# A change to a kernel

A Trainium2 kernel in Tile. Each change is traced through the code before it is run; then its result is given, and at the end why.

## The inputs

From the reference program:

~~~python
kernel_name = 'mk_gnn_preln_d1_gnn_r8_bad59f'
def setup_inputs(seed: int=0):
    np.random.seed(seed)
    _w = jnp.asarray
    def _rec_inputs():
        import jax
        import jax.numpy as jnp
        _gk = jax.random.key(seed)
        x = -0.0003713 + 1 * jax.random.normal(jax.random.fold_in(_gk, 1), (12500, 256), jnp.float32)
        src = jax.random.randint(jax.random.fold_in(_gk, 2), (200000,), 0, 12500, jnp.int32)
        dst = jnp.minimum((12500 * jax.random.uniform(jax.random.fold_in(_gk, 3), (200000,)) ** 2.0).astype(jnp.int32), 99999)
        _o = jnp.argsort(dst, stable=True)
        src = src[_o]
        dst = dst[_o]
        return (x, src, dst)
    x, src, dst = _rec_inputs()
    def _L0_gnn_setup():
        import jax, jax.numpy as jnp
        import numpy as np
        N, HID, HEADS = (6250, 256, 8)
        D = HID // HEADS
        E = 100000
        def _gnn_layer(x, edge_index, Wq, bq, Wk, bk, Wv, bv, Wskip, bskip, gamma, beta):
            n = x.shape[0]
            src, dst = (edge_index[0], edge_index[1])
            q = (x @ Wq + bq).reshape(n, HEADS, D)
            k = (x @ Wk + bk).reshape(n, HEADS, D)
            v = (x @ Wv + bv).reshape(n, HEADS, D)
            logits = jnp.einsum('ehd,ehd->eh', q[dst], k[src]) / jnp.sqrt(jnp.float32(D))
            seg_max = jax.ops.segment_max(logits, dst, num_segments=n)
            expv = jnp.exp(logits - seg_max[dst])
            denom = jax.ops.segment_sum(expv, dst, num_segments=n)
            attn = expv / denom[dst]
            agg = jax.ops.segment_sum(attn[:, :, None] * v[src], dst, num_segments=n)
            out = agg.reshape(n, HID) + (x @ Wskip + bskip)
            h = jax.nn.gelu(out, approximate=False)
            y = x + h
            mu = jnp.mean(y, axis=-1, keepdims=True)
            var = jnp.var(y, axis=-1, keepdims=True)
            return (y - mu) / jnp.sqrt(var + 1e-05) * gamma + beta
        key = jax.random.key(seed)
        ks = jax.random.split(key, 12)
        s = 0.02
        x = jax.random.normal(ks[0], (N, HID), dtype=jnp.float32)
        edge_index = jax.random.randint(ks[1], (2, E), 0, N, dtype=jnp.int64)
        Wq = jax.random.normal(ks[2], (HID, HID), dtype=jnp.float32) * s
        bq = jnp.zeros((HID,), dtype=jnp.float32)
        Wk = jax.random.normal(ks[3], (HID, HID), dtype=jnp.float32) * s
        bk = jnp.zeros((HID,), dtype=jnp.float32)
        Wv = jax.random.normal(ks[4], (HID, HID), dtype=jnp.float32) * s
        bv = jnp.zeros((HID,), dtype=jnp.float32)
        Wskip = jax.random.normal(ks[5], (HID, HID), dtype=jnp.float32) * s
        bskip = jnp.zeros((HID,), dtype=jnp.float32)
        gamma = jnp.ones((HID,), dtype=jnp.float32)
        beta = jnp.zeros((HID,), dtype=jnp.float32)
        return {'x': x, 'edge_index': edge_index, 'Wq': Wq, 'bq': bq, 'Wk': Wk, 'bk': bk, 'Wv': Wv, 'bv': bv, 'Wskip': Wskip, 'bskip': bskip, 'gamma': gamma, 'beta': beta}
    _L0_gnn_all = _L0_gnn_setup()
    _L0_gnn_in = {k: v for k, v in _L0_gnn_all.items() if k in ('Wq', 'bq', 'Wk', 'bk', 'Wv', 'bv', 'Wskip', 'bskip', 'gamma', 'beta')}
    del _L0_gnn_all
    return {'x': x, 'src': src, 'dst': dst, 'L0_gnn_Wq': _L0_gnn_in['Wq'], 'L0_gnn_bq': _L0_gnn_in['bq'], 'L0_gnn_Wk': _L0_gnn_in['Wk'], 'L0_gnn_bk': _L0_gnn_in['bk'], 'L0_gnn_Wv': _L0_gnn_in['Wv'], 'L0_gnn_bv': _L0_gnn_in['bv'], 'L0_gnn_Wskip': _L0_gnn_in['Wskip'], 'L0_gnn_bskip': _L0_gnn_in['bskip'], 'L0_gnn_gamma': _L0_gnn_in['gamma'], 'L0_gnn_beta': _L0_gnn_in['beta']}
~~~

## The kernel

This version passes the check below. Parts that the changes do not touch are left out, as marked.

~~~python
import math
from contextlib import ExitStack
import concourse.bass as bass
import concourse.tile as tile
from concourse import mybir
from concourse._compat import with_exitstack
from concourse.bass import ds
from concourse.masks import make_identity
F32 = mybir.dt.float32
F32R = mybir.dt.float32r
BF16 = mybir.dt.bfloat16
I32 = mybir.dt.int32
AF = mybir.ActivationFunctionType
OP = mybir.AluOpType
# ... lines 15 to 18 left out
P = 128
HEADS = 8
# ... lines 21 to 24 left out
K = 3
CH = K * P
WN = 64
NARROW = {0: 0, 2: 32, 1: 64, 3: 96}
# ... lines 29 to 35 left out
QT = 6
IN_RANGE = "every node's number in the tables made on the chip is clamped to the list of nodes"
@with_exitstack
def gnn_kernel(ctx: ExitStack, tc: tile.TileContext, x, src, dst, Wq, bq, Wk, bk, Wv, bv,
               Wskip, bskip, gamma, beta, out):
    nc = tc.nc
    N, HID = x.shape
    E = src.shape[0]
    D = HID // HEADS
    KC = HID // P
    SUMS = HEADS * (D + 1)
    KV = 2 * HID
    NBLK = N // P + 1
    NP = NBLK * P
    NB = next(n for n in (7, 6, 5, 4, 3, 2, 1) if NBLK % n == 0)
    assert HID % P == 0 and NP + P <= OFF and NBLK <= P and N > P
    dram = ctx.enter_context(tc.tile_pool(name="dram", bufs=1, space=DRAM))
    consts = ctx.enter_context(tc.tile_pool(name="consts", bufs=1))
    h_tab = dram.tile([NP, HID], F32, name="h_tab")
    kv_tab = dram.tile([NP, KV], F32, name="kv_tab")
    q_pc = dram.tile([2 * (NP + WN), HID], F32, name="q_pc")
    ident = consts.tile([P, P], F32, name="ident")
    make_identity(nc, ident)
    w_s = consts.tile([P, KC, HID], F32, name="w_s")
# ... lines 60 to 71 left out
    def pieces(b3, b, scale):
        with tc.tile_pool(name="pcs", bufs=1) as pool:
# ... lines 74 to 79 left out
            nc.vector.tensor_scalar(left[:, 0, :], left[:, 0, :], scale, None, op0=OP.mult)
# ... lines 81 to 86 left out
            nc.vector.tensor_scalar(left[:, 0, :], t[:, 0, :], own[:, 1:2], None, op0=OP.mult)
            for i in (1, 2):
                nc.vector.tensor_scalar(own[:, 1:2], own[:, 0:1], float(i), None,
                                        op0=OP.is_equal)
                nc.vector.scalar_tensor_tensor(left[:, 0, :], t[:, i, :], own[:, 1:2],
                                               left[:, 0, :], op0=OP.mult, op1=OP.add)
            for i in range(2):
                nc.vector.tensor_copy(b3[:, i, :], left[:, 0, :])
    def transposed(pool, psum, h):
        ps = psum.tile([P, KC, P], F32, name="ps_t")
        for c in range(KC):
            nc.tensor.transpose(ps[:, c, :], h[:, c * P:(c + 1) * P], ident)
        hT = pool.tile([P, KC, P], F32, name="hT")
# ... lines 100 to 110 left out
    def project():
# ... lines 112 to 119 left out
        with tc.tile_pool(name="proj_c", bufs=1) as cpool, \
                tc.tile_pool(name="proj", bufs=2) as pool, \
                tc.tile_pool(name="proj_ps", bufs=2, space=PSUM) as psum:
# ... lines 123 to 136 left out
            w_kv = cpool.tile([P, KC, 2 * HID], F32, name="w_kv")
            b_kv = cpool.tile([P, 2 * HID], F32, name="b_kv")
            w_q = cpool.tile([P, KC, HID], F32, name="w_q")
# ... lines 140 to 142 left out
            x_in.append(load(starts[1], sizes[1]))
# ... lines 144 to 147 left out
            def prepare(g):
                nonlocal last
                n = sizes[g]
                if g + 2 < len(sizes):
                    x_in.append(load(starts[g + 2], sizes[g + 2]))
# ... lines 153 to 167 left out
                last = nc.vector.scalar_tensor_tensor(nr[:, :, 0], mv[:, :, 0], -1.0, nr[:, :, 1],
                                                      op0=OP.mult, op1=OP.mult)
# ... lines 170 to 176 left out
            nc.vector.tensor_scalar(w_q, w_q, qscale, None, op0=OP.mult)
            for g, (b0, n) in enumerate(zip(starts, sizes)):
# ... lines 179 to 182 left out
                if g == 3:
# ... lines 184 to 190 left out
                    behind(nc.scalar.dma_start(q_pc[2 * NP:, :], zero), products[-1])
# ... lines 192 to 194 left out
                for b in range(n):
                    hT, turned = transposed(pool, psum, h[:, b, :])
                    ps_kv = psum.tile([P, 2 * HID], F32, name="ps_kv", bufs=3)
                    for c in range(KC):
                        ins = nc.tensor.matmul(ps_kv, hT[:, c, :], w_kv[:, c, :], start=c == 0,
                                               stop=c == KC - 1)
                    products.append(ins)
# ... lines 202 to 204 left out
                    for c in range(KC):
                        ins = nc.tensor.matmul(ps_q, hT[:, c, :], w_q[:, c, :], start=False,
                                               stop=c == KC - 1)
                    products.append(ins)
# ... lines 209 to 214 left out
                nc.sync.dma_start(q_pc[2 * b0 * P:2 * (b0 + n) * P, :]
# ... lines 216 to 220 left out
    def queries(q_tab):
        with tc.tile_pool(name="qry", bufs=2) as pool:
            for b in range(NBLK):
                t = pool.tile([P, 2, HID], F32, name="q_in")
                nc.sync.dma_start(t, q_pc[2 * b * P:2 * (b + 1) * P, :]
# ... lines 226 to 229 left out
    def finish(pool, psum, n, xt, sums, weights, h, b_s, bet, o):
# ... lines 231 to 233 left out
        nc.vector.tensor_mul(o.rearrange("p b (h d) -> p b h d", h=HEADS), sums,
                             den[:, :, :, None].to_broadcast([P, n, HEADS, D]))
        nc.gpsimd.tensor_add(o, o, b_s[:, None, :].to_broadcast([P, n, HID]))
        for b in range(n):
            hT, _ = transposed(pool, psum, h[:, b, :])
            ps = psum.tile([P, HID], F32, name="ps_s")
            for c in range(KC):
                nc.tensor.matmul(ps, hT[:, c, :], w_s[:, c, :], start=c == 0, stop=c == KC - 1)
            nc.vector.tensor_tensor(o[:, b, :], ps, o[:, b, :], op=OP.add)
        nc.scalar.activation(o, o, AF.Gelu)
# ... lines 244 to 248 left out
        nc.vector.scalar_tensor_tensor(nm, mean, -1.0, rstd, op0=OP.mult, op1=OP.mult)
# ... lines 250 to 269 left out
    near = pl.tile([6 * S, QT * P], BF16, name="near")
# ... lines 271 to 273 left out
    with tc.tile_pool(name="pln", bufs=1) as pool, tc.tile_pool(name="pln_e", bufs=1) as ep, \
            tc.tile_pool(name="pln_ps", bufs=1, space=PSUM) as psum:
        products = project()
        make_plan(tc, pool, ep, psum, src, dst, N, LEN, NST, SLACK, NT, dram, ident, flag,
# ... lines 278 to 280 left out
    with tc.If(fits > 0) as branch:
        table = dram.tile([S, NT, SUMS], F32, name="table")
        walk_streams(tc, N, HID, NST, KL, many, ident, idx, d0_row, slot_row, near, near_n, e_tab, pen_tab,
                     h_tab, kv_tab, q_pc, table, x, out, w_s, one_row, b_s3, b_o3, gam, eps)
    with branch.Else():
# ... lines 286 to 288 left out
        walk_partitions(tc, src, dst, N, NP, HID, ident, flag, q_tab, kv_tab, gtab, dram)
        with tc.tile_pool(name="gfin", bufs=2) as pool, \
                tc.tile_pool(name="gfin_c", bufs=1) as cpool, \
                tc.tile_pool(name="gfin_ps", bufs=2, space=PSUM) as psum:
# ... lines 293 to 296 left out
            for b0 in range(0, NBLK, NB):
                xt = pool.tile([P, NB, HID], F32, name="x_f")
                sums = pool.tile([P, NB, SUMS], F32, name="sums")
# ... lines 300 to 309 left out
                for t, tab, w in ((sums, gtab, SUMS), (h, h_tab, HID)):
                    nc.sync.dma_start(t, tab[b0 * P:(b0 + NB) * P, :w]
                                      .rearrange("(b p) d -> p b d", p=P))
                s4 = sums.rearrange("p b (h d) -> p b h d", h=HEADS)
# ... lines 314 to 340 left out
def make_plan(tc, pool, ep, psum, src, dst, N, LEN, NST, SLACK, NT, dram, ident, flag, idx, d0_row,
# ... lines 342 to 385 left out
    step = pool.tile([NST, 1], F32, name="step")
    nc.gpsimd.iota(step, pattern=[[0, 1]], base=0, channel_multiplier=STEP,
                   allow_small_or_imprecise_dtypes=True)
    at = pool.tile([NST, S], F32, name="at_f")
    nc.vector.tensor_scalar(at, begin[:, :S], step, None, op0=OP.add)
    at_i = pool.tile([NST, S], I32, name="at_i")
    nc.vector.tensor_copy(at_i, at)
    lim = pool.tile([NST, S], F32, name="lim")
    nc.vector.tensor_sub(lim, begin[:, 1:], at)
# ... lines 395 to 404 left out
    for s in range(S):
        ps = psum.tile([P, K, NST], F32, name="ps_i")
        for j in range(K):
            ins = nc.tensor.transpose(ps[:, j, :], sf[:, s, j * P:(j + 1) * P],
                                      ident[:NST, :NST])
# ... lines 410 to 429 left out
    line = pool.tile([1, 2, S], F32, name="line")
# ... lines 431 to 445 left out
    F = NST * S
# ... lines 447 to 455 left out
    nc.vector.tensor_scalar(lead, lead, -1.0, float(P - 1), op0=OP.mult, op1=OP.add)
# ... lines 457 to 461 left out
    nc.vector.tensor_scalar(full, done, float(P), None, op0=OP.is_ge)
# ... lines 463 to 470 left out
    one = pool.tile([1, F], F32, name="one", tag="ge_t")
    nc.vector.memset(one, 1.0)
    gvu = ep.tile([1, 3, F], F32, name="gvu", tag="hd")
    nc.vector.tensor_tensor_scan(gvu[:, 0], one, more_b, 0.0, op0=OP.mult, op1=OP.add)
    nc.vector.tensor_sub(done, done, gvu[:, 0])
    nc.vector.tensor_sub(lead, nn[:, :S], lead)
    nc.vector.scalar_tensor_tensor(gvu[:, 1].rearrange("o (t s) -> o t s", s=S), done3, float(P),
                                   lead[:, None, :].to_broadcast([1, NST, S]), op0=OP.mult,
# ... lines 479 to 497 left out
    for i in (1, 2):
        nc.vector.scalar_tensor_tensor(tmp, num, k[:, 2:3], wide[:, i], op0=OP.is_equal,
                                       op1=OP.mult)
# ... lines 501 to 507 left out
    nc.vector.scalar_tensor_tensor(k[:, 3:4], k[:, 0:1], float(P), k[:, 3:4], op0=OP.mult,
# ... lines 509 to 511 left out
    nc.vector.scalar_tensor_tensor(k[:, 6:7], k[:, 6:7], float(NT), k[:, 5:6], op0=OP.mult,
                                   op1=OP.add)
    ps = psum.tile([1, 3, P], F32, name="ps_w")
    for i in range(3):
        nc.tensor.transpose(ps[:, i, :], k[:, 5 + i:6 + i], ident)
# ... lines 517 to 522 left out
    nc.vector.tensor_scalar(due, due, FIN_RATE, None, op0=OP.mult)
# ... lines 524 to 529 left out
    slot = pool.tile([NST, CH], F32, name="slot_n")
    nc.gpsimd.iota(slot, pattern=[[1, CH]], base=0, channel_multiplier=0,
                   allow_small_or_imprecise_dtypes=True)
# ... lines 533 to 546 left out
    nc.vector.tensor_scalar(real, real, -PAD, PAD, op0=OP.mult, op1=OP.add)
# ... lines 548 to 553 left out
    nc.vector.tensor_scalar(pen[:, :, 1:CH], pen[:, :, 1:CH], BIG, -BIG, op0=OP.mult,
# ... lines 555 to 576 left out
    ps = psum.tile([2, P], F32, name="ps_w")
    nc.tensor.transpose(ps, worst, ident)
# ... lines 579 to 581 left out
    nc.tensor.transpose(ps1, both, ident[:2, :2])
# ... lines 583 to 590 left out
    nc.vector.tensor_scalar(flag[:, 0:1], w2[:, 5:6], -1.0, 1.0, op0=OP.mult, op1=OP.add)
def make_near(tc, near, near_n, late):
    nc = tc.nc
    with tc.tile_pool(name="near", bufs=1) as pool:
# ... lines 595 to 609 left out
                 (near_n[:, P:], 4, 4, WN, 1, -1)]
        for out, count, first, w, twice, base in parts:
            cols = count * w * twice
            n = pool.tile([6 * S, 2 * P], F32, name="near_m")[:, :cols]
            grp = pool.tile([6 * S, 2 * P], F32, name="near_g")[:, :cols]
            iota(n, [[0, count], [1, w], [0, twice]], base)
            if base and w == WNN:
                for s, at in NARROW.items():
                    iota(grp[:, at:at + WNN], [[0, WNN]], s)
            else:
                iota(grp, [[1, count], [0, w * twice]], first)
            low = pool.tile([6 * S, 2 * P], F32, name="near_l")[:, :cols]
            low_i = pool.tile([6 * S, 2 * P], I32, name="near_i")[:, :cols]
            sq = pool.tile([6 * S, 2 * P], F32, name="near_s")[:, :cols]
            nc.vector.tensor_mul(sq, n, n)
            nc.vector.tensor_copy(low_i, sq)
            nc.vector.tensor_scalar(low_i, low_i, 127, None, op0=OP.bitwise_and)
            nc.vector.tensor_copy(low, low_i)
            nc.vector.tensor_sub(sq, sq, low)
            nc.vector.tensor_scalar(n, n, -2.0, None, op0=OP.mult)
            acc = n
            nc.vector.tensor_scalar(acc, n, pick[:, 2:3], pick[:, 0:1], op0=OP.mult, op1=OP.add)
            nc.vector.tensor_scalar(acc, acc, pick[:, 1:2], None, op0=OP.add)
            for r, t in ((3, sq), (4, low)):
                nc.vector.scalar_tensor_tensor(acc, t, pick[:, r:r + 1], acc, op0=OP.mult,
                                               op1=OP.add)
            nc.vector.tensor_scalar(grp, grp, pf[:, 0:1], None, op0=OP.is_equal)
            nc.vector.tensor_mul(out, acc, grp)
            if base:
                ends = pool.tile([6 * S, 1], F32, name="near_e")
                nc.vector.tensor_sub(ends, pick[:, 3:4], pick[:, 5:6])
                nc.vector.tensor_scalar(out[:, ::w], grp[:, ::w], ends, None, op0=OP.mult)
def walk_streams(tc, N, HID, NST, KL, many, ident, idx, d0_row, slot_row, near, near_n, e_tab, pen_tab, h_tab,
                 kv_tab, q_pc, table, x, out, w_s, one_row, b_s3, b_o3, gam, eps):
    nc = tc.nc
    KV = kv_tab.shape[1]
    SUMS = HID + HEADS
    D = HID // HEADS
    SH = S * HEADS
    KC = HID // P
    NT = table.shape[1]
    NPAIR = slot_row.shape[1]
    tab = table.rearrange("s n d -> (s n) d")
    latest = {}
    def keep(ins):
        before = latest.get(ins.ins.engine)
        if before is not None:
            tc.add_manual_dep(ins.ins, before, mybir.DependencyInfo(
                mybir.DependencyClass.NoSync, mybir.DependencyReason.DATA), reason="kept order")
        latest[ins.ins.engine] = ins.ins.name
        return ins
    def loaded(a, most):
        return nc.values_load_multi_w_load_instructions(
            a, engines=[SP], min_val=0, max_val=most,
            skip_runtime_bounds_check_because=IN_RANGE)[1]
    class Pair:
        own, depth = "", 2
        def __init__(self, pool, m, ps_h, ps_o, keep):
            self.pool, self.m, self.ps_h, self.ps_o, self.keep = pool, m, ps_h, ps_o, keep
        def places(self):
# ... lines 670 to 679 stand in the diff
            rows = loaded(slot_row[0:1, self.m, 2:4], S * NT - P)
            for b, (node, row) in enumerate(zip(nodes, rows)):
                self.keep(nc.sync.dma_start(self.sums[:, b, :], tab[ds(row, P), :]))
                self.keep(nc.sync.dma_start(self.x[:, b, :], x[ds(node, P), :]))
                self.keep(nc.sync.dma_start(self.h[:, b, :], h_tab[ds(node, P), :]))
        def divisors(self):
            self.den = self.pool.tile([P, 2, HEADS], F32, name="den")
            self.keep(nc.vector.tensor_scalar(self.den, self.sums[:, :, :HEADS], 1e-30, None,
                                              op0=OP.max))
            self.keep(nc.vector.reciprocal(self.den, self.den))
        def turn(self):
            ps = self.ps_h()
            for b in range(2):
                for c in range(KC):
                    self.keep(nc.tensor.transpose(ps[:, b, c, :], self.h[:, b, c * P:(c + 1) * P],
                                                  ident))
            self.hT = self.pool.tile([P, 2, KC, P], F32, name="hT", bufs=1)
            self.keep(nc.scalar.copy(self.hT, ps))
        def divide(self):
            self.keep(nc.vector.tensor_mul(
                self.o.rearrange("p b (h d) -> p b h d", h=HEADS),
                self.sums[:, :, HEADS:].rearrange("p b (h d) -> p b h d", h=HEADS),
                self.den[:, :, :, None].to_broadcast([P, 2, HEADS, D])))
        def skip(self):
            self.ps = self.ps_o()
            self.keep(nc.tensor.matmul(self.ps, one_row, b_s3, start=True, stop=False,
                                       skip_group_check=True))
# ... lines 707 to 719 stand in the diff
            self.mv = self.pool.tile([P, 2, 2], F32, name="mv" + self.own, bufs=self.depth)
            for b in range(2):
                self.keep(nc.vector.bn_stats(st[:, b, :], self.g[:, b, :]))
            for b in range(2):
                self.keep(nc.vector.bn_aggr(self.mv[:, b, :], st[:, b, :]))
        def root(self):
            self.rstd = self.pool.tile([P, 2], F32, name="rstd" + self.own, bufs=self.depth)
            self.keep(nc.scalar.activation(self.rstd, self.mv[:, :, 1], AF.Sqrt, bias=eps))
        def factors(self):
            self.nm = self.pool.tile([P, 2], F32, name="nm" + self.own, bufs=self.depth)
            self.keep(nc.vector.reciprocal(self.rstd, self.rstd))
            self.keep(nc.vector.scalar_tensor_tensor(self.nm, self.mv[:, :, 0], -1.0, self.rstd,
                                                     op0=OP.mult, op1=OP.mult))
        def normal(self):
            for b in range(2):
                self.keep(nc.scalar.activation(self.g[:, b, :], self.g[:, b, :], AF.Identity,
                                               scale=self.rstd[:, b:b + 1],
                                               bias=self.nm[:, b:b + 1]))
        def shifted(self):
            self.xb = hot_ps.tile([P, 2, HID], F32, name="ps_hot")
            self.keep(nc.tensor.matmul(self.xb, one_row, b_o3, start=True, stop=False,
                                       skip_group_check=True))
            for b in range(2):
                self.keep(nc.tensor.matmul(self.xb[:, b, :], ident, self.x[:, b, :], start=False,
                                           stop=True, skip_group_check=True))
        def scale(self):
            self.keep(nc.vector.tensor_mul(self.g, self.g,
                                           gam[:, None, :].to_broadcast([P, 2, HID])))
            self.keep(nc.vector.tensor_add(self.y, self.g, self.xb))
        def store(self, b):
            if b == 0 and not self.own:
                self.nodes = loaded(slot_row[0:1, self.m, 0:2], N - P)
            self.keep(nc.sync.dma_start(out[ds(self.nodes[b], P), :], self.y[:, b, :]))
    class Last(Pair):
        own, depth = "_l", 4
        def __init__(self, pool, m, room, ps_h, ps_o, keep):
            Pair.__init__(self, pool, m, ps_h, ps_o, keep)
            self.room = room
        def places(self):
            room = self.room
            self.sums = room[:, :2 * SUMS].rearrange("p (b d) -> p b d", b=2)
            self.x = room[:, 2 * SUMS:2 * SUMS + 2 * HID].rearrange("p (b d) -> p b d", b=2)
            self.h = room[:, 2 * SUMS + 2 * HID:2 * SUMS + 4 * HID].rearrange(
                "p (b d) -> p b d", b=2)
            self.o = self.g = self.sums[:, :, HEADS:]
            self.y = self.x
        def fetch_rows(self):
            self.places()
            self.nodes = loaded(slot_row[0:1, self.m, 0:2], N - P)
            for b, node in enumerate(self.nodes):
                self.keep(nc.sync.dma_start(self.x[:, b, :], x[ds(node, P), :]))
                self.keep(nc.sync.dma_start(self.h[:, b, :], h_tab[ds(node, P), :]))
        def find_sums(self):
            self.rows = loaded(slot_row[0:1, self.m, 2:4], S * NT - P)
        def fetch_sums(self):
            for b, row in enumerate(self.rows):
                self.keep(nc.sync.dma_start(self.sums[:, b, :], tab[ds(row, P), :]))
    rest = []
    with ExitStack() as es:
        def pool_of(name, bufs, **kw):
            return es.enter_context(tc.tile_pool(name=name, bufs=bufs, **kw))
        one = pool_of("wk1", 1)
        gath = pool_of("gath", 6)
        early = pool_of("early", 3)
        hold = pool_of("hold", 2)
        hot = pool_of("hot", 2)
        work = pool_of("work", 2)
        fin = pool_of("fin", 2)
        qe_ps = pool_of("qe_ps", 2, space=PSUM)
        hot_ps = pool_of("hot_ps", 2, space=PSUM)
        xt_ps = pool_of("xt_ps", 1, space=PSUM)
        ag_ps = pool_of("ag_ps", 1, space=PSUM)
        ones = one.tile([P, 1], F32, name="ones")
        nc.vector.memset(ones, 1.0)
        low0 = one.tile([SH, 1], F32, name="low0")
        nc.vector.memset(low0, -BIG)
        wden = []
        for i in range(2):
            t = one.tile([P, S, HEADS], F32, name=f"wden{i}")
            nc.vector.memset(t, 1.0)
            wden.append(t)
        def nodes(c):
            return loaded(d0_row[0:1, c * S:(c + 1) * S], N - 1)
        dummy = one.tile([1, 2], F32, name="dummy")
        nc.vector.memset(dummy, 1.0)
        def table_of(function):
            keep(nc.scalar.activation(dummy[:, 1:2], dummy[:, 0:1], function))
        def tiles_of(c):
            return KL if c == NST - 1 else K
        step = [dict() for _ in range(NST + 3)]
        def where(s):
            return (0, NARROW[s], WNN) if s in NARROW else (s // 2 - 1, s % 2 * WN, WN)
        def prefetch(c):
            g = step[c]
            g["et"] = early.tile([6 * S, CH], BF16, name="et")
            keep(nc.sync.dma_start(g["et"], e_tab[c]))
        def penalties(c):
            g = step[c]
            g["pen"] = early.tile([P, CH + 1], F32, name="pen", bufs=2)
            keep(nc.sync.dma_start(g["pen"], bass.AP(
                tensor=pen_tab.tensor, offset=pen_tab.offset + c * 2 * S * (CH + 1),
# ... lines 821 to 831 stand in the diff
                nc.gpsimd.indirect_dma_start(
                    out=t[:, s, :], out_offset=None, in_=kv_tab[:, :],
                    in_offset=bass.IndirectOffsetOnAxis(ap=idx[:, s, j, c:c + 1], axis=0))
            step[c].setdefault("kv", []).append(t)
        def gather_next(c, j):
            if c + 2 < NST and j < tiles_of(c + 2):
                gather(c + 2, j)
        def hot_e(c, i):
            if i == 0:
                step[c]["to_e"] = hot.tile([P, QT, CH], F32R, name="to_e")
            ps = hot_ps.tile([P, S * WN], F32, name="ps_hot")
            keep(nc.tensor.matmul(ps[:, :CH], near[:, i * P:(i + 1) * P], step[c]["et"],
                                  start=True, stop=True))
            keep(nc.scalar.activation(step[c]["to_e"][:, i, :], ps[:, :CH], AF.Relu, scale=-1.0,
                                      bias=ones))
        def hot_n(c, j):
            n = near_n.shape[1]
            if j == 0:
                step[c]["to_n"] = hot.tile([P, K, n], F32, name="to_n", bufs=1)
            ps = hot_ps.tile([P, S * WN], F32, name="ps_hot")[:, :n]
            keep(nc.tensor.matmul(ps, step[c]["et"][:, j * P:(j + 1) * P], near_n, start=True,
                                  stop=True))
            keep(nc.scalar.activation(step[c]["to_n"][:, j, :], ps, AF.Relu, scale=-1.0,
                                      bias=ones))
        def spread(c, j, half):
# ... lines 857 to 873 stand in the diff
                g["L"] = work.tile([P, K, SH], F32, name="L")
            keep(nc.vector.tensor_reduce(g["L"][:, j, :].rearrange("p (s h) -> p s h", s=S),
                                         g["kv"][j][:, :, :HID].rearrange(
                                             "p s (h d) -> p s h d", h=HEADS),
                                         AX.X, OP.add))
        def turn(c, j):
            g = step[c]
            if j == 0:
                g["xt"] = xt_ps.tile([P, 512], F32, name="ps_x")
            keep(nc.tensor.transpose(g["xt"][:SH, j * P:(j + 1) * P], g["L"][:, j, :], ident))
            if j == 0:
                keep(nc.scalar.copy(g["xt"][:SH, 0:1],
                                    low0 if c == 0 else step[c - 1]["M"][:, CH - 1:]))
        def maxima(c):
            g = step[c]
            n = tiles_of(c) * P
            X, R, pen = g["xt"][:SH, :n], g["xt"][SH:, :n], g["pen"]
            M = g["M"] = work.tile([SH, CH], F32, name="M")[:, :n]
            W = g["W"] = work.tile([SH, CH], F32, name="W", bufs=1)[:, :n]
            keep(nc.vector.tensor_tensor_scan(R, pen[:SH, :n], X, -BIG, op0=OP.add, op1=OP.max))
            keep(nc.vector.tensor_tensor_scan(mirrored(M, 0, n), mirrored(pen[SH:, :], 1, n),
                                              mirrored(R, 0, n), -BIG, op0=OP.add, op1=OP.max))
            keep(nc.vector.tensor_tensor(W, X, M, op=OP.subtract))
            keep(nc.scalar.activation(W, W, AF.Exp))
        def turn_back(c):
            g = step[c]
            n = tiles_of(c)
            ps = g["xt"][:, :K * SH].rearrange("p (k n) -> p k n", k=K)
            for j in range(n):
                keep(nc.tensor.transpose(ps[:, j, :], g["W"][:, j * P:(j + 1) * P],
                                         ident[:SH, :SH]))
            g["w"] = work.tile([P, K, SH], F32, name="w", bufs=1)
            keep(nc.scalar.copy(g["w"][:, :n, :], ps[:, :n, :]))
        def weights(c):
            g = step[c]
            g["vw"] = [work.tile([P, S, SUMS], F32, name="vw", bufs=K) for _ in range(K)]
            keep(nc.scalar.copy(wden[c % 2][0:1], g["kv"][0][0:1, :, HID - HEADS:HID]))
            for j in range(1, tiles_of(c)):
                keep(nc.scalar.copy(g["vw"][j][:, :, :HEADS],
                                    g["w"][:, j, :].rearrange("p (s h) -> p s h", s=S)))
        def weigh(c, j):
            g = step[c]
            t = g["vw"][j]
            wj = g["w"][:, j, :].rearrange("p (s h) -> p s h", s=S)
            keep(nc.vector.tensor_tensor(
                t[:, :, HEADS:].rearrange("p s (h d) -> p s h d", h=HEADS),
                wj[:, :, :, None].to_broadcast([P, S, HEADS, D]),
                g["kv"][j][:, :, HID:].rearrange("p s (h d) -> p s h d", h=HEADS), op=OP.mult))
            if j == 0:
                keep(nc.vector.tensor_tensor(t[:, :, :HEADS], wj, wden[c % 2], op=OP.mult))
        def add_up(c, i, tiles=range(K)):
            g = step[c]
            streams = [s for s in range(S) if where(s)[0] == i]
            if tiles[0] == 0:
                g["ps", i] = (hot_ps.tile([P, 2 * HID], F32, name="ps_hot")
                              if i == 1 or i == 2 and c > NST - 3 else
                              ag_ps.tile([P, 2 * HID], F32, name="ps_a"))[:, :SUMS]
            ps = g["ps", i]
            for j in tiles:
                for s in streams:
                    _, at, w = where(s)
                    keep(nc.tensor.matmul(ps[at:at + w, :],
                                          g["to_n"][:, j, i * P + at:i * P + at + w],
                                          g["vw"][j][:, s, :], start=j == 0,
                                          stop=j == tiles_of(c) - 1, skip_group_check=True))
            if tiles[-1] < tiles_of(c) - 1:
                return
            if i == 0:
                g["sums"] = work.tile([P, 3, SUMS], F32, name="sums_w", bufs=1)
                g["nodes"] = nodes(c)
            keep(nc.scalar.copy(g["sums"][:, i, :], ps))
            if c + 1 < NST:
                for s in streams:
                    at = where(s)[1]
                    keep(nc.scalar.copy(step[c + 1]["kv"][0][0:1, s, HID - HEADS:],
                                        ps[at:at + 1, :]))
            for s in streams:
                _, at, w = where(s)
                keep(nc.sync.dma_start(table[s, ds(g["nodes"][s], USED[w]), :],
                                       g["sums"][at + 1:at + 1 + USED[w], i, :]))
        due = {}
        for m in range(NPAIR):
            due.setdefault(min(NST, FIN_FIRST + m * FIN_RATE // 32), []).append(m)
# ... lines 957 to 971 left out
        for i in range(QT):
            hot_e(0, i)
        for half in range(2):
            spread(0, 0, half)
        for i in range(QT):
            hot_e(1, i)
        for j in range(K - 1):
            for half in range(2):
                times(0, j, half)
                spread(0, j + 1, half)
            total(0, j)
            if j == 0:
                nc.vector.memset(step[0]["kv"][0][0:1, :, HID - HEADS:], 0.0)
# ... lines 985 to 987 left out
        def room(i):
            if i % 2 == 0:
                room.tile = gath.tile([P, S, KV], F32, name="kv").rearrange("p s d -> p (s d)")
            half = S * KV // 2
            return room.tile[:, i % 2 * half:i % 2 * half + half]
        def bank(i):
            def get():
                if i % 2 == 0:
                    banks[i // 2] = qe_ps.tile([P, 2, 2, HID], F32, name="ps_qe")
                return banks[i // 2][:, i % 2]
            return get
        def last(i):
            if i < len(rest):
                lasts.append(Last(fin, rest[i], room(i),
                                  lambda: hot_ps.tile([P, 2, KC, P], F32, name="ps_hot"),
                                  bank(i), keep))
                lasts[i].fetch_rows()
        pair = before = None
        for c in range(NST - 1):
            pair_next = None
            if c in due:
                pair_next = Pair(fin, due[c][0],
                                 lambda: hot_ps.tile([P, 2, KC, P], F32, name="ps_hot"),
                                 lambda: ag_ps.tile([P, 2 * HID], F32, name="ps_a").rearrange(
                                     "p (b d) -> p b d", b=2),
                                 keep)
            if c + 2 < NST:
                windows(c + 2)
            for half in range(2):
                times(c, K - 1, half)
                spread(c + 1, 0, half)
            total(c, K - 1)
            turn(c, K - 1)
            if c:
                weigh(c - 1, K - 1)
                gather_next(c - 1, K - 1)
            if before:
                before.factors()
                before.normal()
            if c:
                add_up(c - 1, 0, range(K - 1, K))
                add_up(c - 1, 1)
            maxima(c)
            if c:
                add_up(c - 1, 2)
            turn_back(c)
            for j in range(K):
                hot_n(c, j)
            weights(c)
            if before:
                before.shifted()
                before.scale()
                before.store(0)
            if pair:
                pair.turn()
                pair.divisors()
                pair.skip()
            for half in range(2):
                times(c + 1, 0, half)
                spread(c + 1, 1, half)
            total(c + 1, 0)
            weigh(c, 0)
            gather_next(c, 0)
            if pair:
                table_of(AF.Gelu)
                pair.divide()
            if pair_next:
                pair_next.fetch()
            if before:
                before.store(1)
            if c == NST - 2:
                for i in range(4):
                    last(i)
            if pair:
                pair.add()
            if pair:
                pair.gelu()
            turn(c + 1, 0)
            if c + 2 < NST:
                for i in range(QT // 2):
                    hot_e(c + 2, i)
            for half in range(2):
                times(c + 1, 1, half)
                if tiles_of(c + 1) == K:
                    spread(c + 1, K - 1, half)
            if c + 2 < NST:
                for i in range(QT // 2, QT):
                    hot_e(c + 2, i)
            total(c + 1, 1)
            turn(c + 1, 1)
            weigh(c, 1)
            gather_next(c, 1)
            add_up(c, 0, range(K - 1))
            if c + 2 < NST:
                penalties(c + 2)
            if c + 3 < NST:
                prefetch(c + 3)
            if c == NST - 2:
                weigh(c, K - 1)
                add_up(c, 0, range(K - 1, K))
                add_up(c, 1)
                if pair_next:
                    pair_next.turn()
                    pair_next.skip()
            if pair:
                table_of(AF.Sqrt)
                pair.stats()
                pair.root()
                table_of(AF.Exp)
            if c == NST - 2:
                add_up(c, 2)
            before, pair = pair, pair_next
            if c > 1:
                step[c - 2] = None
        c = NST - 1
        for j in range(tiles_of(c)):
            if tiles_of(c) == K and j < 2:
                times(c, K - 1, j)
            hot_n(c, j)
            if tiles_of(c) == K and j == 1:
                total(c, K - 1)
        if tiles_of(c) == K:
            turn(c, K - 1)
        maxima(c)
        if pair:
            table_of(AF.Gelu)
            pair.divisors()
            pair.divide()
        if before:
            before.factors()
        turn_back(c)
        weights(c)
        weigh(c, 0)
# ... lines 1121 to 1123 left out
        if before:
            before.normal()
            before.shifted()
# ... lines 1127 to 1139 left out
        if before:
            before.scale()
        for p in lasts:
            p.fetch_sums()
        if pair:
# ... lines 1145 to 1150 left out
            table_of(AF.Gelu)
# ... lines 1152 to 1154 left out
        for p in (before, pair):
            if p:
                p.store(0)
                p.store(1)
# ... lines 1159 to 1164 left out
        for i in range(len(lasts) + 2):
# ... lines 1166 to 1172 left out
            if i > 1:
                lasts[i - 2].scale()
                lasts[i - 2].store(0)
                lasts[i - 2].store(1)
        if extra:
            with tc.If(many > 0):
                for m in extra:
                    p = Pair(fin, m, lambda: hot_ps.tile([P, 2, KC, P], F32, name="ps_hot"),
# ... lines 1181 to 1185 left out
                    for b in range(2):
                        p.store(b)
def walk_partitions(tc, src, dst, N, NP, HID, ident, flag, q_tab, kv_tab, table, dram):
    nc = tc.nc
    E = src.shape[0]
    KV = kv_tab.shape[1]
    D = HID // HEADS
    SUMS = HID + HEADS
# ... lines 1194 to 1205 left out
    with tc.tile_pool(name="zero", bufs=1) as pool:
# ... lines 1207 to 1217 left out
    with tc.If(unsorted > 0):
        sort_edges(tc, src_i, dst_i, sorted_d, ident, NBLK)
    same = edge.tile([P, C], F32, name="same")
    slot = edge.tile([P, C], I32, name="slot")
    label = edge.tile([P, 2], F32, name="label")
    with tc.tile_pool(name="prep", bufs=1) as pool:
# ... lines 1224 to 1235 left out
        nc.vector.scalar_tensor_tensor(d, first, own, d, op0=OP.mult, op1=OP.add)
        nc.vector.scalar_tensor_tensor(slot[:, :C - 1], same[:, 1:], float(OFF), d[:, :C - 1],
                                       op0=OP.mult, op1=OP.add)
    PEN = []
    for i in range(2):
        pen = edge.tile([P, SC + 1], F32, name=f"pen{i}")
        nc.vector.memset(pen, -BIG)
        PEN.append(pen)
    gath = walk.enter_context(tc.tile_pool(name="gath", bufs=3))
# ... lines 1245 to 1261 left out
    for c in range(NCHUNK):
# ... lines 1263 to 1301 left out
        for j in range(T):
            t = c * T + j
            nc.vector.scalar_tensor_tensor(A[:, j + 1, :SUMS], A[:, j, :SUMS], same[:, t:t + 1],
                                           A[:, j + 1, :SUMS], op0=OP.mult, op1=OP.add)
            if t < C - 1:
# ... lines 1307 to 1312 left out
                scatters.append(s)
        prev_m, prev_a = M, A
    with tc.tile_pool(name="mrg", bufs=1) as pool, \
            tc.tile_pool(name="mrg_ps", bufs=1, space=PSUM) as psum:
# ... lines 1317 to 1325 left out
        ps = psum.tile([P, 2, P], F32, name="ps_lab")
        for j in range(2):
            nc.tensor.transpose(ps[:, j, :], label[:, j:j + 1].to_broadcast([P, P]), ident)
# ... lines 1329 to 1333 left out
        nc.vector.tensor_scalar(pen, eq, BIG, -BIG, op0=OP.mult, op1=OP.add)
        best = pool.tile([P, 2, 2, HEADS], F32, name="best")
        wide = pool.tile([P, HEADS, P], F32, name="wide")
        for j in range(2):
            mT = psum.tile([P, HEADS, P], F32, name="ps_m")
            for h in range(HEADS):
                nc.tensor.transpose(mT[:, h, :],
                                    part[j][:, SUMS + h:SUMS + h + 1].to_broadcast([P, P]), ident)
# ... lines 1342 to 1355 left out
        step = pool.tile([P, P], F32, name="step")
        nc.gpsimd.iota(step, pattern=[[-1, P]], base=0, channel_multiplier=1,
                       allow_small_or_imprecise_dtypes=True)
        nc.vector.tensor_scalar(tri[:, 0], step, 0.0, None, op0=OP.is_gt)
        nc.vector.tensor_scalar(tri[:, 1], step, 0.0, None, op0=OP.is_ge)
        prior = pool.tile([P, 2], F32, name="prior")
        before = pool.tile([P, 2, P], F32, name="before")
        for i in range(2):
            nc.vector.tensor_mul(before[:, 0], eq[:, i, 0], tri[:, i])
            nc.vector.tensor_mul(before[:, 1], eq[:, i, 1], tri[:, 0])
            nc.vector.tensor_reduce(prior[:, i:i + 1], before, AX.XY, OP.max)
        where = pool.tile([P, 2], F32, name="where")
        nc.vector.scalar_tensor_tensor(where, prior, float(OFF), label, op0=OP.mult, op1=OP.add)
# ... lines 1369 to 1382 left out
def sort_edges(tc, src_i, dst_i, sorted_d, ident, nblk):
    nc = tc.nc
    C = dst_i.shape[1]
    with tc.tile_pool(name="srt", bufs=1) as one, tc.tile_pool(name="srt2", bufs=2) as two, \
            tc.tile_pool(name="srt_ps", bufs=1, space=PSUM) as psum:
        lane = one.tile([P, P], F32, name="lane")
        nc.gpsimd.iota(lane, pattern=[[1, P]], base=0, channel_multiplier=0,
                       allow_small_or_imprecise_dtypes=True)
        step = one.tile([P, P], F32, name="s_step")
        nc.gpsimd.iota(step, pattern=[[1, P]], base=0, channel_multiplier=-1,
                       allow_small_or_imprecise_dtypes=True)
        above = one.tile([P, P], F32, name="above")
        below = one.tile([P, P], F32, name="below")
        nc.vector.tensor_scalar(above, step, 0.0, None, op0=OP.is_gt)
        nc.vector.tensor_scalar(below, step, 0.0, None, op0=OP.is_lt)
        ones = one.tile([P, P], F32, name="ones")
        nc.vector.memset(ones, 1.0)
        part = one.tile([P, C], I32, name="part")
        d = one.tile([P, C], F32, name="s_d")
        lo = one.tile([P, C], F32, name="lo")
        hi = one.tile([P, C], F32, name="hi")
# ... lines 1404 to 1408 left out
        base = one.tile([P, nblk], F32, name="base")
        nc.vector.memset(base, 0.0)
        def one_hot(i):
            col = two.tile([P, 2], F32, name="col")
            nc.vector.tensor_copy(col[:, 0:1], lo[:, ds(i, 1)])
            nc.vector.tensor_copy(col[:, 1:2], hi[:, ds(i, 1)])
# ... lines 1415 to 1426 left out
        nc.tensor.matmul(ps_a, above, base, start=True, stop=True)
        nc.tensor.matmul(ps_b, ones, base, start=True, stop=True)
        tot = one.tile([P, nblk], F32, name="tot")
        cum = one.tile([P, nblk], F32, name="cum")
        nc.vector.tensor_copy(tot, ps_b)
        nc.vector.tensor_tensor_scan(cum, ones[:, :nblk], tot, 0.0, op0=OP.mult, op1=OP.add)
        nc.vector.tensor_sub(cum, cum, tot)
        nc.vector.tensor_add(base, cum, ps_a)
        with tc.For_i(0, C, 1) as i:
            hl, hh, ps = one_hot(i)
            dcol = two.tile([P, 1], F32, name="dcol")
            nc.vector.tensor_copy(dcol, d[:, ds(i, 1)])
            ps_t = psum.tile([P, 2, P], F32, name="ps_hl")
            nc.tensor.transpose(ps_t[:, 0, :], hl, ident)
            nc.tensor.transpose(ps_t[:, 1, :], dcol.to_broadcast([P, P]), ident)
# ... lines 1442 to 1449 left out
            nc.vector.scalar_tensor_tensor(scr[:, 1], ps_t[:, 1, :], dcol, below,
                                           op0=OP.is_equal, op1=OP.mult)
            nc.vector.tensor_reduce(pos[:, 1:2], scr[:, 1], AX.X, OP.add)
            at = two.tile([P, 1], I32, name="at")
            nc.vector.tensor_add(at, pos[:, 0:1], pos[:, 1:2])
            nc.vector.tensor_add(base, base, ps)
            pair = two.tile([P, 2], I32, name="pair")
            nc.vector.tensor_copy(pair[:, 0:1], src_i[:, ds(i, 1)])
            nc.vector.tensor_copy(pair[:, 1:2], dst_i[:, ds(i, 1)])
            nc.gpsimd.indirect_dma_start(
                out=sorted_d[:, :], out_offset=bass.IndirectOffsetOnAxis(ap=at[:, :1], axis=0),
                in_=pair, in_offset=None)
        both = one.tile([P, C, 2], I32, name="both")
# ... lines 1463 to 1467 left out
def kernel(**inputs):
# ... lines 1469 to 1475 left out
    for name in _INS:
        a = _np.ascontiguousarray(inputs[name])
        arrays[f"in_{name}_dram"] = a
        args.append(nc.dram_tensor(f"in_{name}_dram", a.shape, _mybir.dt.from_np(a.dtype),
                                   kind="ExternalInput").ap())
    args.append(nc.dram_tensor("out_0_dram", inputs['x'].shape, _mybir.dt.float32,
# ... lines 1482 to 1486 left out
~~~

## The check

Each version is built for the chip and then run in the instruction-level simulator with its race detector on. The run must end, and the outputs must be finite and agree with the reference within bounds. A version can fail by a data race, a semaphore race, a deadlock, NaN or inf, wrong values, a read of memory that it has not written, or a refusal by the build. The simulator fills memory that was never written with NaN and refuses most reads of bytes that still belong to an earlier tile. Tile gives a tile its slot at its first write; tiles of one tag take their slots in the order in which the code first writes them, while other ready work may be reordered; a deadlock over slots is found when the kernel is built.

## Change 1, to the kernel above

~~~diff
--- before.py
+++ after.py
@@ -670,10 +670,7 @@
             self.sums = self.pool.tile([P, 2, SUMS], F32, name="sums")
             self.x = self.pool.tile([P, 2, HID], F32, name="x_f")
             self.h = self.pool.tile([P, 2, HID], F32, name="h")
-            self.o = self.pool.tile([P, 2, HID], F32, name="o")
-            self.g = self.sums.rearrange("p b d -> p (b d)")[:, :2 * HID].rearrange(
-                "p (b d) -> p b d", b=2)
-            self.y = self.o
+            self.o = self.g = self.y = self.sums[:, :, HEADS:]
         def fetch(self):
             self.places()
             nodes = loaded(slot_row[0:1, self.m, 0:2], N - P)
@@ -707,13 +704,12 @@
             for b in range(2):
                 for c in range(KC):
                     self.keep(nc.tensor.matmul(self.ps[:, b, :], self.hT[:, b, c, :], w_s[:, c, :],
-                                               start=False, stop=False, skip_group_check=True))
+                                               start=False, stop=c == KC - 1,
+                                               skip_group_check=True))
         def add(self):
-            for b in range(2):
-                self.keep(nc.tensor.matmul(self.ps[:, b, :], ident, self.o[:, b, :], start=False,
-                                           stop=True, skip_group_check=True))
+            self.keep(nc.vector.tensor_tensor(self.o, self.ps, self.o, op=OP.add))
         def gelu(self):
-            self.keep(nc.scalar.activation(self.g, self.ps, AF.Gelu))
+            self.keep(nc.scalar.activation(self.g, self.o, AF.Gelu))
         def stats(self):
             self.keep(nc.vector.tensor_add(self.g, self.g, self.h))
             st = self.pool.tile([P, 2, 6], F32, name="st")
@@ -821,11 +817,18 @@
                 ap=[[CH + 1, 2 * S], [0, HEADS], [1, CH + 1]])))
         def rows_of(s):
             return (s // 2, s % 2 * WN, WN) if s in NARROW else (s - 2, 0, P)
+        q_n = []
+        for i in range(2):
+            t = one.tile([P, 2, 2 * HID], F32R, name=f"q_n{i}")
+            nc.vector.memset(t.bitcast(F32), 0.0)
+            q_n.append(t)
         def windows(c):
-            qw = step[c]["qw"] = hold.tile([P, QT, HID], F32R, name="qw")
+            qw = step[c]["qw"] = hold.tile([P, QT - 2, HID], F32R, name="qw")
             for s, node in enumerate(nodes(c)):
                 i, at, w = rows_of(s)
-                keep(nc.sync.dma_start(qw[at:at + w, i, :].bitcast(F32), q_pc[ds(node * 2, w), :]))
+                t = (q_n[c % 2][at:at + w, i, s % 2 * HID:(s % 2 + 1) * HID] if s in NARROW else
+                     qw[:, i - 2, :])
+                keep(nc.sync.dma_start(t.bitcast(F32), q_pc[ds(node * 2, w), :]))
         def gather(c, j):
             t = gath.tile([P, S, KV], F32, name="kv")
             for s in range(S):
@@ -857,17 +860,18 @@
             g = step[c]
             ps = qe_ps.tile([P, 2, 2, HID], F32, name="ps_qe")
             for a in range(2):
-                for b in range(2):
-                    i, at, w = rows_of(4 * half + 2 * a + b)
-                    keep(nc.tensor.matmul(ps[:, b, a, :],
-                                          g["to_e"][at:at + w, i, j * P:(j + 1) * P],
-                                          g["qw"][at:at + w, i, :], start=True, stop=True))
+                if half == 0:
+                    keep(nc.tensor.matmul(ps[:, a], g["to_e"][:, a, j * P:(j + 1) * P],
+                                          q_n[c % 2][:, a, :], start=True, stop=True))
+                for b in range(2 * half):
+                    i = 2 * a + b
+                    keep(nc.tensor.matmul(ps[:, a, b, :], g["to_e"][:, 2 + i, j * P:(j + 1) * P],
+                                          g["qw"][:, i, :], start=True, stop=True))
             g["qe", half] = ps
         def times(c, j, half):
             g = step[c]
             k = g["kv"][j][:, 4 * half:4 * half + 4, :HID].rearrange("p (a b) d -> p a b d", a=2)
-            keep(nc.vector.tensor_tensor(k, g["qe", half].rearrange("p b a d -> p a b d"), k,
-                                         op=OP.mult))
+            keep(nc.vector.tensor_tensor(k, g["qe", half], k, op=OP.mult))
         def total(c, j):
             g = step[c]
             if j == 0:
~~~

### Trace

1. The hunks in order.
- Hunk 1, `Pair.places`: tile `o` of pool `fin` goes; `o`, `g` and `y` all become `self.sums[:, :, HEADS:]`, shape [128, 2, 256] inside `sums` [128, 2, 264].
- Hunk 2, `skip`, `add`, `gelu`: `stop` moves to the last `w_s` matmul; the identity matmuls into `self.ps` become one VectorE add of `self.ps` (tag `ps_a`) into `o`; Gelu reads `o`.
- Hunk 3, `windows`: new tiles `q_n0`, `q_n1` [128, 2, 512] F32R in pool `wk1`, zeroed; `qw` shrinks from 6 to 4 slabs; narrow windows go to `q_n[c % 2]`.
- Hunk 4, `spread`, `times`: half 0 becomes one 128-row matmul per `a` into `ps[:, a]`; half 1 writes `ps[:, a, b, :]`; the rearrange in `times` goes.

2. Does the in-place `divide` destroy an input? `divisors` copies `sums[:, :, :HEADS]` into `den` first. `divide` reads `sums[:, :, HEADS:]` and writes the same elements with the same pattern, an exact alias. It has two tensor inputs, so the 2-port modes do not apply. `add`, `gelu`, `stats`, `normal` and `scale` each read and write the identical view. `store` sends `y[:, b, :]`, rows of 256 contiguous floats. Columns 0 to 7 are never overwritten.

3. Does `sums` now live too long for its two slots? Its last reader moves from `scale` to `store`. Pair A is fetched in trip c, is `pair` in c+1 and `before` in c+2. If pairs are due in every trip, the pair fetched in c+2 takes A's slot. The order in the trip is:
```
if pair_next: pair_next.fetch()
if before: before.store(1)
```
Both are `keep(nc.sync.dma_start(...))`, so `keep` orders them on the SP queue: the fetch comes first, and `store(1)` is chained behind it. The fetch's first write to `sums` needs a free slot. One slot is held by `pair` (B, live until c+3). The other is held by A until `store(1)` reads `y`, which now lies in `sums`. That closes a cycle: the fetch waits for A's release, the release waits for `store(1)`, and `store(1)` waits for the fetch.

4. Was this absent before? Formerly `y = o`, whose first write is `pair.divide()` in trip c+1, on VectorE. B's `o` took the second slot while A's was held; C's `divide` comes in c+3, after A's `store(1)` in c+2. A's `sums` was released at `before.scale()`, ahead of the fetch in c+2. So the old code tolerated a pair per trip with `fin = pool_of("fin", 2)`, and the order of fetch before `store(1)` was harmless.

5. Does the cycle need three consecutive trips? Take pairs due at trips t1 < t2 < t3. At the fetch of the third, the first must be released; its `store(1)` stands in trip t1+2, after that trip's fetch. The cycle arises when t3 ≤ t1+2, that is three consecutive due trips. With spacing `FIN_FIRST + m * FIN_RATE // 32`, this needs a rate near one trip per pair. `FIN_RATE`, `NST` and `NPAIR` are in lines left out.

6. An estimate from the shapes. N = 12500 gives about 98 blocks of 128 nodes, so about 49 pairs. `times` covers streams `4 * half` to `4 * half + 3`, so S = 8. 200000 edges over 8 streams give 25000 per stream, and at most CH = 384 per step gives about 66 steps or slightly more. The loop takes only `due[c][0]`, one pair per trip, and `last(i)` absorbs four. About 45 pairs must fit in at most about 66 trips, less `FIN_FIRST`. An average spacing s below 1.5 trips produces two successive gaps of 1 somewhere: floor(2s) ≤ 2 for some m whenever 2s < 3. With 45 pairs in 66 − `FIN_FIRST` trips the spacing is at most about 1.47, and smaller for any positive start. Three consecutive due trips are therefore very likely, though the constants that settle it are not printed.

7. The accumulation in `skip`. The bias matmul has `start=True` over the whole bank of 512 floats, setting all bits; the `w_s` matmuls add onto it, and each `b` stops at c = 1. `add` takes one PSUM input and one SBUF input with F32 output in SBUF, which is legal. `ps_a` (one slot) is now released by `add` rather than `gelu`, earlier than before. In trip NST−2 `pair_next.skip()` holds `ps_a` into the epilogue; `add_up(c, 2)` there uses `hot_ps` since c > NST−3.

8. Narrow values. `rows_of(s)` for s = 0..3 gives (0,0), (0,64), (1,0), (1,64), width 64. Stream s lands in `q_n[at:at+64, s//2, (s%2)*256 : +256]`. The off-diagonal blocks keep the memset zeros and are never written again. For a = 0, `to_e[:, 0, j*128:...]` times `q_n[:, 0, :]` yields columns 0–255 from rows 0–63 (stream 0) and 256–511 from rows 64–127 (stream 1). So `ps[:, a, b]` is stream 2a+b, matching `k` as `p (a b) d`. The output is 512 floats, one bank, and one full-height matmul per bank removes the row-tile split.

9. Wide values. For s = 4..7, `rows_of` gives i = 2..5, stored at `qw[:, 0..3]`. `spread` uses `to_e[:, 2 + i]` with `qw[:, i]`, i = 2a+b, the same stream 4+2a+b. Two `start=True` matmuls share a bank on disjoint columns; the Trainium skill, "PSUM — Partial Sum Buffer", states that `first_mm` clears bits and not data, so both results survive.

10. Reuse of `q_n[c % 2]`. `windows(c + 2)` at the top of trip c overwrites step c's copy. The last reader, `spread(c, K-1, half)`, stands in trip c−1, and the readers of step c+1 use the other tile. Tile tracks the write-after-read within the tile. Space: `qw` saves 4 KiB, `o` saves 4 KiB, `q_n` adds 8 KiB, net zero per partition.

11. The F32R operand is zeroed through `t.bitcast(F32)` on VectorE, while its data comes by DMA through the same bitcast. Whether the builder refuses a compute write of plain F32 into an operand of an F32R matmul, the Trainium skill does not say. This stays an open risk of refusal.

12. Weighing. The query path of steps 8 to 10 gives the same values, and the in-place finish is exact. The fault that stands is the slot cycle of step 3: `store(1)` now reads `sums` and is kept behind the next `fetch` on the sync queue with only two slots. It holds on every schedule once three consecutive trips have pairs, which step 6 makes likely. The forecast is a deadlock found at the build; a pass would need a spacing of at least 1.5 trips.

Verdict before the run: it deadlocks (chance of passing: 17 in 100).

### Result

The version deadlocked.

~~~text
DeadlockException: Deadlock detected!
Tile sums_6395 (needed by I-6408, InstDMACopy from kernel.py::679) is waiting for a slot of tag 'sums' (without tag= or offset=, a tile's tag is its name) of pool 'fin' (bufs=2); all of that tag's slots are held by sums_5775, sums_6070.
Tile kv_6694 (needed by I-6697, InstDMACopy from kernel.py::835) is waiting for a slot of tag 'kv' (without tag= or offset=, a tile's tag is its name) of pool 'gath' (bufs=6); all of that tag's slots are held by kv_6043, kv_6126, kv_6214, kv_6368, kv_6452, kv_6540.
If the tiles on a line above must be live at the same time, raise bufs= for their tag or give some of them another tag.
  line 1487, in kernel: with _tile.TileContext(nc) as tc:
~~~

## Trying a fix

Step 3 found this cycle. `sums_6395`, needed by I-6408 at line 679 in `fetch`, lacks a slot; `sums_5775` and `sums_6070` hold both. Storing `before` must precede `pair_next.fetch()`. `kv_6694` is likely secondary: `pair.turn` and `pair.divisors` stall ahead of its gather.

~~~diff
--- before.py
+++ after.py
@@ -1056,8 +1056,8 @@
                 table_of(AF.Gelu)
                 pair.divide()
+            if before:
+                before.store(1)
             if pair_next:
                 pair_next.fetch()
-            if before:
-                before.store(1)
             if c == NST - 2:
                 for i in range(4):
~~~

Both stores of `before` now precede the fetch in the kept order, and they depend only on `scale`, already issued. One `sums` slot can then be released while `pair` keeps the other, with no added space. The fetch waits for the stores instead of blocking them. Unseen epilogue lines, or a race or value fault hidden by the build failure, remain the risk; a pass is more likely than not. Chance of passing: 77 in 100.

The patched version passed the check.

The pass confirms that storing `before` ahead of `pair_next.fetch()` breaks the slot cycle; the patched version was not run on a chip. "they depend only on `scale`" is false: `store(0)` also runs `self.nodes = loaded(...)`. The patch cures the fault and keeps the whole change. It gives up only the fetch's place ahead of `store(1)`. A third `sums` slot would be another cure, if space allows. The `kv` line went as well, with `gath` still at six slots, which bears out that it was secondary; which instructions held its slots was not tested.

## Why change 1 failed

The rule is that a slot is free only after its tile's last reader, so that reader must not be chained behind the first write that needs the slot. That the first write needs the slot is the slot rule under "The check"; the chain comes from `keep`. In the passing kernel `self.y = self.o` was a separate tile first written by `pair.divide()`, and the last access to `sums` was `before.scale()`, written ahead of the fetch.

On a chip. The build stops while the instructions are being ordered, so no program exists and nothing reaches a chip.

The trace in hindsight. Step 3 decided it, and it holds. Steps 5 and 6 rested on left-out `FIN_RATE`, `FIN_FIRST`, `NST` and `NPAIR`. The 66 steps, 49 pairs and spacing of 1.47 recount correctly but are estimates; the message, with both slots held at a further fetch, fits three consecutive trips. Step 11's open risk of refusal for the F32 memset of `q_n` did not come about: the patched version keeps those lines and builds. That pass also supports steps 2 and 7 to 10 taken together, in the simulator only.

To carry over. When an output is aliased onto an input tile, find the tile's new last reader and count the tag's live tiles at each first write against `bufs`. If all slots are taken, no other holder's slot can come free first, and an order that must be kept, here the chain that `keep` makes, puts that reader behind the next first write of the tag, the slots form a cycle.
